# A change to a kernel

A Trainium2 kernel in raw Bass. Each change is traced through the code before it is run; then its result is given, and at the end why.

## The inputs

From the reference program:

~~~python
kernel_name = 'mk_perceiver_d2_seqx_r4_f9fba0'
~~~

The reference program's inputs, by name, type and shape:

~~~text
x: float32 [1, 256, 512]
ctx_2048: float32 [1, 4096, 512]
L0_xattn_Wq: float32 [512, 2048]
L0_xattn_Wk: float32 [512, 2048]
L0_xattn_Wv: float32 [512, 2048]
L0_xattn_Wo: float32 [2048, 512]
L0_attn_W_qkv: float32 [512, 1536]
L0_attn_W_out: float32 [512, 512]
L0_attn_b_out: float32 [512]
L0_ffn_W_up: float32 [512, 512]
L0_ffn_W_down: float32 [512, 512]
L0_ffn_W_gate: float32 [8, 512]
L0_ffn_W_expert: float32 [512, 512]
L1_xattn_W_qkv: float32 [1536, 512]
L1_xattn_W_o: float32 [512, 512]
L1_xattn_beta_q: float32 []
L1_xattn_beta_k: float32 []
L1_xattn_gate: float32 []
L1_xattn_log_tau: float32 []
L1_attn_W_qkv: float32 [512, 1536]
L1_attn_b_qkv: float32 [1536]
L1_attn_W_proj: float32 [512, 512]
L1_attn_b_proj: float32 [512]
L1_ffn_router_w: float32 [64, 512]
L1_ffn_w1: float32 [64, 192, 512]
L1_ffn_v1: float32 [64, 192, 512]
L1_ffn_w2: float32 [64, 192, 512]
~~~

## The kernel

This version passes the check below. Parts that the changes do not touch are left out, as marked.

~~~python
from contextlib import ExitStack
import numpy as np
import concourse.bass as bass
from concourse import mybir
F32 = mybir.dt.float32
F32R = mybir.dt.float32r
BF16 = mybir.dt.bfloat16
U32 = mybir.dt.uint32
ALU = mybir.AluOpType
ACT = mybir.ActivationFunctionType
AX = mybir.AxisListType
P = 128
# ... lines 13 to 17 left out
NCH = NKV // CH
CT = CH // P
XH, XHD = 16, 128
# ... lines 21 to 31 left out
NH = XH * NCH
# ... lines 33 to 41 left out
    def done(self, instruction):
        self.count += 1
        instruction.then_inc(self.sem, 1)
    def wait(self, e):
        e.wait_ge(self.sem, self.count)
def build(nc, a, out):
    ctx = ExitStack()
    with ctx:
# ... lines 50 to 77 left out
        own = Steps(vector_step)
# ... lines 79 to 112 left out
        HPQ = 4
        QW = HPQ * XHD
        QUADS = XH // HPQ
        LATE = XH - HPQ
# ... lines 117 to 131 left out
        MAX_PLACE = WV_PLACE + 4 * (2 * DT * QW + 2 * T + 2 * CH + D)
# ... lines 133 to 139 left out
        mx_late, = place(MAX_PLACE + 4 * 6 * T, ("mx_late", [P, CT, T], F32))
        esum_late, = place(MAX_PLACE, ("esum_late", [P, CT // 2, T], F32))
        oT_lo, mx_folded = place(MAX_PLACE + 4 * 3 * T, ("oT_lo", [P, T], F32R), ("mx_folded", [P, T], F32))
# ... lines 143 to 154 left out
        v_dram = nc.dram_tensor("v_dram", [XH, NCH, P, CT, 2, XHD], F32, kind="Internal").ap()
# ... lines 156 to 164 left out
        scored, s_stored, max_folded, max_ready, shifted, raised, e_rounded, e_split, e_summed = sems(
            "scored s_stored max_folded max_ready shifted raised e_rounded e_split e_summed")
# ... lines 167 to 173 left out
        for h in range(XH):
            qo_order += [("wo", h)] + ([("wq", h + 3)] if h + 3 < XH else [])
        qo_value = {which: 16 * (n + 1) for n, which in enumerate(qo_order)}
        SUMMED = XH - 2
        parts_order = [("wq", 0), ("wq", 1), ("wq", 2)]
        for h in range(1, XH - 2):
            parts_order += ([("wo", h - 1), ("o", h - 1)] if h <= LATE else []) + [("wq", h + 2)]
        parts_value = {which: n + 1 for n, which in enumerate(parts_order)}
        def q_bank(h):
            return banks[FIRST_Q_BANK if h < 2 else V_BANKS[0] if h < LATE + 2 else V_BANKS[1]]
# ... lines 184 to 189 left out
        def folded(h):
            return h - LATE + 1
        def k_place(n):
            return (k2_hi, k2_lo, V_BANKS[0]) if n > LATE * NCH + NCH and n % 2 else (k_hi, k_lo, K_BANK)
        def k_before(n):
            return n if n <= LATE * NCH + NCH else n - 1 if n > LATE * NCH + NCH + 1 else 0
        HALVES = (0, 1)
        def of_chunk(j, m=None):
            return slice(j * CT, (j + 1) * CT) if m is None else slice(j * CT + m * CT // 2, j * CT + (m + 1) * CT // 2)
        def reached(n, m=None):
            return n + 1 + (n > TAIL or n == TAIL and m != 0)
        def e_place(n):
            return e2_parts if n >= LATE * NCH and n % 2 else e_parts
# ... lines 203 to 212 left out
        def v_ring(n):
            late = n - LATE * NCH
# ... lines 215 to 217 left out
            turns = late // 2 if n < TAIL else (TAIL - LATE * NCH) // 2 * (b < 2) + (n - TAIL) // 4
            return (v_back, v_late, v_tail0, v_tail1)[b], v_in[b], 16 * (turns + 1 + (LATE * NCH if b == 0 else QUADS - 1 if b >= 2 else 0))
# ... lines 220 to 222 left out
        def half_at(h, j):
            g, step = h // HPQ, (h % HPQ, j)
            return g * 2 * DT + HALF_STEPS.index(step) if g < QUADS - 2 and step in HALF_STEPS else None
        def has_halves(h):
            return any(half_at(h, j) is not None for j in range(NCH))
# ... lines 228 to 233 left out
        def starts_quad(h):
            return h < LATE and h % HPQ == 0
        def units(h, j):
            if h >= LATE:
                return []
            s = h % HPQ * NCH + j
            first = (h // HPQ + 1) * KVT
            return [] if s == 0 else [first, first + 1] if s == 1 else [first + s]
        def sync_cross(e):
# ... lines 243 to 252 left out
            def load_wk(h):
                if h < XH:
# ... lines 255 to 300 left out
            for j in range(NCH):
                if 1 <= j < NCH - 2:
                    load_ctx(j + 2)
                for m in range(2):
# ... lines 305 to 307 left out
                    if i is not None:
                        spill_piece(i)
                    i = piece_at(j, m + 1)
                    if i is not None and (j > 0 or m == 1):
# ... lines 312 to 314 left out
            for h in range(XH):
                for j in range(NCH):
                    if j == 0:
# ... lines 318 to 321 left out
                        elif h < XH - 1:
                            e.wait_ge(q_projected, h + 2)
                            load_qo(qo_order.index(("wo", h - 1)))
                        if h == XH - 2:
# ... lines 326 to 328 left out
                    if j == 1 and h == XH - 1:
                        e.wait_ge(y_projected, h)
                        load_qo(qo_order.index(("wo", h)))
                    if j == NCH - 2 and has_halves(h):
                        load_wk(h + 2)
                    for u in units(h, j):
                        spill(u)
                    if j == 5 and 0 < h < XH - 1:
                        e.wait_ge(y_projected, h)
                        load_qo(qo_order.index(("wq", h + 2) if h + 2 < XH else ("wo", h)))
                    if half_at(h, j) is not None:
                        spill_half(half_at(h, j))
                    if half_at(h, j + 1) is not None:
                        load_half(h, half_at(h, j + 1))
        def tensor_cross(e):
            def project_q(h):
# ... lines 345 to 347 left out
                if h >= 2:
                    e.wait_ge(v_split, units(h - 2, NCH - 1)[0] if h < LATE + 2 else QUADS * KVT)
# ... lines 350 to 397 left out
            def weigh(h, j):
# ... lines 399 to 420 left out
                if h == XH - 1:
# ... lines 422 to 431 left out
            def finish_head(h):
# ... lines 433 to 435 left out
                if h >= SUMMED:
                    e.wait_ge(x_added, TT * (h - SUMMED + 1))
                    e.wait_ge(wqo_in, qo_value["wo", h])
                elif h >= LATE:
                    e.wait_ge(scaled, h + 1)
                    e.wait_ge(wqo_in, qo_value["wo", h])
                else:
                    e.wait_ge(qo_split, TT + parts_value["o", h])
                for i in range(TT):
                    tokens = slice(i * P, (i + 1) * P)
                    if h < LATE:
# ... lines 447 to 452 left out
                if h == XH - 1:
# ... lines 454 to 468 left out
            for h in range(LATE):
                for j in range(NCH):
# ... lines 471 to 477 left out
                    for u in units(h, j):
# ... lines 479 to 484 left out
            for h in range(LATE, XH - 1):
                for j in range(NCH):
# ... lines 487 to 494 left out
                    if j == NCH - 1 and h + 2 < XH:
                        project_q(h + 2)
            h = XH - 1
# ... lines 498 to 503 left out
        def scalar_cross(e):
# ... lines 505 to 549 left out
            def store_scores(h, j):
# ... lines 551 to 561 left out
                if n == NH - 1:
                    e.wait_ge(max_folded, XH)
# ... lines 564 to 569 left out
            def round_e(h, j, m=None):
                n = h * NCH + j
                if n > LATE * NCH + 1:
                    e.wait_ge(weighed, n - 1)
                elif n and n <= LATE * NCH:
# ... lines 575 to 594 left out
            for j in range(NCH):
# ... lines 596 to 604 left out
                if piece_at(j, 0) is not None:
# ... lines 606 to 615 left out
                if piece_at(j, 1) is not None:
                    round_piece(piece_at(j, 1))
            for h in range(LATE):
                for j in range(NCH):
                    if j == 0:
# ... lines 621 to 624 left out
                        for u in units(h, 0):
# ... lines 626 to 630 left out
                        continue
# ... lines 632 to 641 left out
                    for u in units(h, j):
                        round_v(u)
                    if half_at(h, j) is not None:
                        round_half(half_at(h, j))
                    if j == 3 and h:
                        round_qo("wo", h - 1)
# ... lines 648 to 650 left out
            for h in range(LATE, XH - 1):
# ... lines 652 to 660 left out
                for j in range(1, NCH):
# ... lines 662 to 668 left out
                    if j == 3 and h == LATE:
                        round_qo("wo", h - 1)
                        round_o(h - 1)
                    if j + 1 == NCH - 1 and h + 2 < XH:
                        round_wk(h + 2)
                        round_qo("wq", h + 2)
            h = XH - 1
            store_scores(h, NCH - 1)
            for m in HALVES:
                raise_scores(h, 0, m)
                round_e(h, 0, m)
            for j in range(1, NCH):
                raise_scores(h, j)
                round_e(h, j)
            e.wait_ge(sum_ready, h)
            e.wait_ge(weighed, NH + 1)
            e.copy(esum_t[:], banks[SUM_BANK][:, 0:T]).then_inc(sum_folded, 1)
        def vector_cross(e):
            def split_wk(h):
                e.wait_ge(wk_rounded, h + 1)
                e.tensor_tensor(wk_lo[:], wk_raw[:], wk_hi[:].bitcast(F32), ALU.subtract).then_inc(wk_split, 1)
            def split_wv(m):
                cs = WV_HALVES[m]
                e.wait_ge(wv_rounded, m + 1)
                e.tensor_tensor(wv_lo[:, cs], wv_first[:, cs], wv_hi[:, cs].bitcast(F32), ALU.subtract).then_inc(wv_split, 1)
            def split_piece(i):
                e.wait_ge(wv_rounded, i + 3)
                e.tensor_tensor(wv_piece[:, 1, :], wv_raw, wv_piece[:, 0, :].bitcast(F32), ALU.subtract).then_inc(wv_split, 1)
            def split_half(i):
                e.wait_ge(wv_rounded, halves_done(i + 1) + 1)
                e.tensor_tensor(wv_raw[:, HALF:].bitcast(F32R), wv_raw[:, HALF:], wv_raw[:, 0:HALF], ALU.subtract).then_inc(wv_split, 1)
            def split_q(h):
                e.wait_ge(q_rounded, h + 1)
                e.scalar_tensor_tensor(q_lo[:], q_bank(h)[:, 0:T], Q_SCALE, q_hi[:].bitcast(F32),
                                       ALU.mult, ALU.subtract).then_inc(q_split, 1)
            def split_x(i):
                tokens = slice(i * P, (i + 1) * P)
                e.wait_ge(ln_xT, i + 1)
                e.wait_ge(ln_xn, TT)
                e.tensor_tensor(xT_lo[:, :, tokens], twin[:, i * D:(i + 1) * D].rearrange("p (c t) -> p c t", c=DT),
                                xT_hi[:, :, tokens].bitcast(F32), ALU.subtract).then_inc(qo_split, 1)
            def split_qo(which, h):
                e.wait_ge(qo_rounded, parts_value[which, h])
                e.tensor_tensor(wqo_lo[:], wqo_raw[:], wqo_hi[:].bitcast(F32), ALU.subtract).then_inc(qo_split, 1)
            def split_o(h):
                e.wait_ge(qo_rounded, parts_value["o", h])
                e.tensor_tensor(oT_lo[:], oT[:], oT_hi[:].bitcast(F32), ALU.subtract).then_inc(qo_split, 1)
            def split_ctx(j):
                b, _ = landing[j]
                for n, cs in enumerate(CTX_HALVES if j == 0 else (slice(0, DT),)):
                    e.wait_ge(ctx_rounded, j + 2 if j else n + 1)
                    e.tensor_tensor(cT_lo[:, j, cs], ctx_raw[b][:, cs], cT_hi[:, j, cs].bitcast(F32),
                                    ALU.subtract).then_inc(ctx_split, 1)
            def split_k(h, j):
                n = h * NCH + j
                hi, lo, b = k_place(n)
                e.wait_ge(k_rounded, n + 1)
                e.tensor_tensor(lo[:], banks[b][:], hi[:].bitcast(F32), ALU.subtract).then_inc(k_split, 1)
            def keep_max(h, j):
                n = h * NCH + j
                Sj = S[:, j * CT:(j + 1) * CT, :]
                e.wait_ge(s_stored, n + 1)
                if h > LATE:
                    return keep_max_late(h, j)
                if j == 0 and h:
                    e.wait_ge(max_ready, h)
                for i in range(CT):
                    if j == 0 and i == 0:
                        continue
                    first = j == 0 and i == 1
                    if not first:
                        own.wait(e)
                    t = e.tensor_tensor(mx[:], Sj[:, 0] if first else mx[:], Sj[:, i], ALU.max)
                    if j < NCH - 1 or i < CT - 1:
                        own.done(t)
                if j == NCH - 1:
                    t.then_inc(max_folded, 1)
            def keep_max_late(h, j):
                if j == 0:
                    return
                Sj = S[:, j * CT:(j + 1) * CT, :]
                if j == 1:
                    e.wait_ge(max_folded, h)
                    if h == LATE + 1:
                        e.wait_ge(*v_spilled(QUADS * KVT - 2))
                        e.wait_ge(*v_spilled(QUADS * KVT - 1))
                    own.done(e.tensor_tensor(mx_late[:], S[:, 0:CT, :], Sj, ALU.max))
                else:
# ... lines 757 to 770 stand in the diff
                own.wait(e)
                e.tensor_tensor(mx_folded[:], mx_folded[:], mx_late[:, 0, :], ALU.max).then_inc(max_folded, 1)
            def shift(h, j, m=None):
                n = h * NCH + j
                Sj = S[:, of_chunk(j, m), :]
                if j == 0:
                    e.wait_ge(max_ready, h + 1)
                if n == NH - 1:
                    e.wait_ge(s_stored, NH)
                e.tensor_tensor(Sj, Sj, mrow[:].unsqueeze(1).to_broadcast([P, CT if m is None else CT // 2, T]), ALU.subtract).then_inc(shifted, 1)
            def sum_e(h, j):
                n = h * NCH + j
                Sj = S[:, j * CT:(j + 1) * CT, :]
                e.wait_ge(raised, n + 1)
                if j == 0:
                    if h:
                        e.wait_ge(sum_ready, h)
                    if h == LATE:
                        e.wait_ge(max_ready, h + 1)
                else:
                    e.wait_ge(e_summed, summed(h, j - 1))
                total = esum[:] if h < LATE else esum_late[:]
                parts = [Sj[:, i] for i in range(CT)] if h < LATE else [Sj[:, 0:2], Sj[:, 2:4]]
                if j == 0:
                    parts[0:2] = [(parts[0], parts[1])]
                for n, part in enumerate(parts):
                    if n:
                        own.wait(e)
                    l, r = part if j == 0 and n == 0 else (total, part)
                    t = e.tensor_tensor(total, l, r, ALU.add)
                    if n < len(parts) - 1:
                        own.done(t)
                t.then_inc(e_summed, 1)
            def split_e(h, j, m=None):
                n = h * NCH + j
                hi, lo = (e_place(n)[:, l, of_chunk(0, m), :] for l in range(2))
                e.wait_ge(e_rounded, reached(n, m))
                if n == 0:
                    e.wait_ge(*v_spilled(KVT - 3))
                e.tensor_tensor(lo, S[:, of_chunk(j, m), :], hi.bitcast(F32), ALU.subtract).then_inc(e_split, 1)
            def split_v(u):
                place_of, b = v_places(u)
                e.wait_ge(v_rounded, u + 1)
                e.tensor_tensor(place_of[:, :, 1, :].bitcast(F32R), banks[b][:].rearrange("p (q d) -> p q d", q=HPQ),
                                place_of[:, :, 0, :].bitcast(F32), ALU.subtract).then_inc(v_split, 1)
            def move_o(h):
                e.wait_ge(weighed, NCH * (h + 1))
                if h:
                    e.wait_ge(y_projected, h)
                e.tensor_reduce(oT[:], banks[O_BANK][:].rearrange("p (a t) -> p t a", t=T), AX.X, ALU.add).then_inc(o_moved, 1)
            def fold_sum(h):
# ... lines 822 to 830 stand in the diff
            def invert_sum(h):
                e.wait_ge(sum_ready, h + 1)
                if h > SUMMED:
                    e.wait_ge(x_added, TT * (h - SUMMED + 1))
                e.reciprocal(small[:, 0:TT], banks[O_BANK][:, T:T + TT]).then_inc(scaled, 1)
            def add_heads():
                e.wait_ge(x_in, 32)
                e.wait_ge(y_projected, SUMMED)
                for i in range(TT):
                    e.tensor_tensor(x[:, i, :], banks[Y_BANKS[i]][:], x[:, i, :], ALU.add).then_inc(x_added, 1)
            def add_tile(h, i):
                e.wait_ge(y_projected, h + 1)
                e.wait_ge(scaled, h + 1)
                e.scalar_tensor_tensor(x[:, i, :], banks[Y_BANKS[i]][:], small[:, i:i + 1], x[:, i, :],
                                       ALU.mult, ALU.add).then_inc(x_added, 1)
            def add_head(h):
                for i in range(TT):
                    add_tile(h, i)
            e.wait_ge(x_in, 16)
            for i in range(TT):
                norm_stats(e, 0, i)
            split_wk(0)
            for i in range(TT):
                norm_apply(e, 0, i, xn0)
            split_ctx(0)
            for i in range(TT):
                split_x(i)
            split_qo("wq", 0)
            split_wv(0)
            for j in range(NCH):
                split_k(0, j)
                if j == 0:
                    split_wv(1)
                    split_q(0)
                if j == NCH - 1:
                    split_wk(1)
                split_v(CT * j)
                keep_max(0, j)
                split_v(CT * j + 1)
                if piece_at(j, 0) is not None:
                    split_piece(piece_at(j, 0))
                if j + 1 < NCH:
                    split_ctx(j + 1)
                else:
                    shift(0, 0)
                if j == 2:
                    split_qo("wq", 1)
                split_v(CT * j + 2)
                if j == NCH - 1:
                    split_e(0, 0)
                split_v(CT * j + 3)
# ... lines 882 to 941 stand in the diff
                split_k(h + 1, 1)
                split_e(h, 1)
                sum_e(h, 1)
                shift(h, 2)
                for j in range(1, NCH):
                    if j + 2 < NCH:
# ... lines 948 to 961 stand in the diff
                        split_o(h - 1)
                    if j == 5 and h == XH - 2:
                        add_heads()
                    if j + 1 == NCH - 1 and h + 2 < XH:
                        split_wk(h + 2)
                        split_qo("wq", h + 2)
            h = XH - 1
            keep_last_max()
            move_o(h - 1)
            fold_sum(h - 1)
            own.done(e.tensor_scalar(ones_r[:], ident[:], 0.0, 1.0, ALU.mult, ALU.add))
            own.wait(e)
            for m in HALVES:
                shift(h, 0, m)
            invert_sum(h - 1)
            shift(h, 1)
            for m in HALVES:
                split_e(h, 0, m)
            for j in range(1, NCH):
                if j + 1 < NCH:
                    shift(h, j + 1)
                split_e(h, j)
            add_head(h - 1)
            move_o(h)
            invert_sum(h)
            xn1 = att_mem[0][5]
            for i in range(TT):
                add_tile(h, i)
                e.wait_ge(x_added, CROSS_DONE - TT + i + 1)
                norm_stats(e, 1, i)
            for i in range(TT):
                norm_apply(e, 1, i, xn1)
        def gpsimd_cross(e):
            def load_v(n):
                h, j = divmod(n, NCH)
                buf, sem, _ = v_ring(n)
                late = n - LATE * NCH
                last = h // HPQ * KVT + CT * (j + 1) - 1
                if n and late <= 0:
                    e.wait_ge(weighed, n)
                elif n - TAIL in (2, 3):
                    e.wait_ge(scored, NH)
                    e.wait_ge(k_projected, NH)
                elif n > TAIL + 1:
                    e.wait_ge(weighed, n - 3)
                elif late >= 2:
                    e.wait_ge(weighed, n - 1)
                else:
                    e.wait_ge(*v_spilled(KVT - 5)) if n == 0 else e.wait_ge(v_projected, QUADS * KVT)
                if last < KVT:
                    e.wait_ge(*v_spilled(last - 1))
                e.wait_ge(*v_spilled(last))
                e.dma_start(buf[:], v_dram[h, j].bitcast(F32R)).then_inc(sem, 16)
            def load_wv(g):
                e.wait_ge(v_projected, KVT * g)
                e.wait_ge(half_in, 16 * halves_done(2 * DT * (g - 1)))
                for m in range(2):
                    e.dma_start(wv_parts[:, :, 2 * m:2 * m + 2, :], wv_dram[g - 1, m].bitcast(F32R)).then_inc(v_in[2 + m], 16)
            def largest_score(h):
                e.wait_ge(max_folded, h + 1)
                if h:
                    e.wait_ge(shifted, NCH * h)
                e.partition_all_reduce(mrow[:], mx[:] if h <= LATE else mx_folded[:], P, bass.bass_isa.ReduceOp.max).then_inc(max_ready, 1)
            def add_sums(h):
                if h < LATE:
                    e.wait_ge(e_summed, summed(h, NCH - 1))
                else:
                    e.wait_ge(sum_folded, folded(h))
                if h:
                    e.wait_ge(scaled, h)
                e.partition_all_reduce(esum_t[:], esum[:] if h < LATE else mx[:], P, bass.bass_isa.ReduceOp.add).then_inc(sum_ready, 1)
            for h in range(XH):
                for j in range(NCH):
                    n = h * NCH + j
                    if h == 0 and j == 0:
                        largest_score(0)
                    if j == 0 and starts_quad(h) and h:
                        load_wv(h // HPQ + 1)
                    if h < LATE:
                        load_v(n)
                        if n == 0:
                            load_wv(1)
                    elif n == LATE * NCH:
                        load_v(n)
                        load_v(n + 1)
                    elif n < TAIL:
                        load_v(n + 1)
                    elif n == TAIL:
                        load_v(n + 2)
                        load_v(n + 3)
                        largest_score(h)
                        load_v(n + 1)
                    elif n + 3 < NH:
# ... lines 1055 to 1063 stand in the diff
        SHG = P // SHD
        RING = 2 * SHG
        def att_memory(tag):
            return place(
                WORK, (f"{tag}w_qkv", [P, 3, DT, D], F32), (f"{tag}w_out", [P, DT, D], F32), (f"{tag}b_out", [P, D], F32),
                (f"{tag}b_qk", [P, 8], F32), (f"{tag}b_v", [P, D], F32), (f"{tag}xn", [P, TT, D], F32),
                (f"{tag}qkT", [P, 8, T], F32), (f"{tag}v", [P, TT, D], F32), (f"{tag}q8", [P, 4, T], BF16), (f"{tag}k8", [P, 4, T], BF16),
                (f"{tag}v8", [P, TT, D], F32), (f"{tag}eT", [P, RING, TT * T], F32), (f"{tag}inv", [P, T], F32),
                (f"{tag}mx", [P, 2, TT, SHG], F32), (f"{tag}rest", [P, TT, SHG], F32), (f"{tag}sc", [P, 32], F32))
        att_mem = (att_memory("l0_"), att_memory("l1_"))
        w_gate, w_router = place(WORK + 82 * KB, ("w_gate", [P, DT, NE0], F32), ("w_router", [P, DT, E], F32))
        negs, negsT, ones_bf, ident_bf, ones_32 = place(
            WORK + 82 * KB + 4 * (DT * NE0 + DT * E), ("negs", [P, 2, TT, P], BF16), ("negsT", [P, 2, T], BF16),
            ("ones_bf", [P, P], BF16), ("ident_bf", [P, P], BF16), ("ones_32", [P, SHD], F32))
        att_w_in = sems("att_wq_in att_wk_in att_wv_in")
        att_wout_in, att_b_in = sems("att_wout_in att_b_in")
        ATT_B, ATT_W = (16, 64), (16, 48)
        qk_projected, qk_moved, av_projected, av_moved = sems("qk_projected qk_moved av_projected av_moved")
        mag_found, mag_max, quant_scaled, quant_mag, quant_val, quant_done = sems(
            "mag_found mag_max quant_scaled quant_mag quant_val quant_done")
        as_done, as_max, as_negs, as_turned, as_moved, as_doneT, as_raised, as_summed, as_weighed, ao_moved = sems(
            "as_done as_max as_negs as_turned as_moved as_doneT as_raised as_summed as_weighed ao_moved")
        att_out, = sems("att_out")
        W_BANK = twin[:, D:2 * D]
        def row_bank(r):
            return banks[r % 3][:]
        def turned_bank(r):
            return banks[3 + r][:] if r < 3 else twin[:, 0:D]
        def sum_bank(f):
            return W_BANK[:, T:2 * T] if f < 2 else banks[(0, 5)[f - 2]][:, 0:T]
        def value_bank(f):
            return W_BANK[:, 0:T] if f < 3 else banks[4][:, 0:T]
        def qk_bank(k, n):
            return banks[n][:] if k == 0 or n in (0, 2) else (banks[3][:], twin[:, 0:D])[n // 2]
        def v_bank(k, i):
            return banks[4 + i][:] if k == 0 or i == 0 else W_BANK
        OUT_OF = (banks[2], banks[1])
        QK_ORDER = ((1, 3, 5, 7), (1, 5, 3, 7))
        def head_rows(r):
            return slice(SHD * r, SHD * (r + 1))
        def project_qk(e, k, features, lo, hi):
            w = att_mem[k][0]
            for f in features:
                if f % 4 == 0:
                    e.wait_ge(att_w_in[f // 4], ATT_W[k])
                t = matmuls(e, qk_bank(k, f // 2)[:, f % 2 * T + lo:f % 2 * T + hi],
                            [(w[:, f // 4, c, f % 4 * P:(f % 4 + 1) * P], xT[:, c, lo:hi]) for c in range(DT)])
                if f % 2 and hi == T:
                    t.then_inc(qk_projected, 1)
        def project_values(e, k, i):
            w = att_mem[k][0]
            e.wait_ge(att_w_in[2], ATT_W[k])
            e.wait_ge(ln_xT, TT * (1 if k == 0 else 4) + i + 1)
            matmuls(e, v_bank(k, i), [(xT[:, c, i * P:(i + 1) * P], w[:, 2, c, :]) for c in range(DT)]).then_inc(av_projected, 1)
        def gpsimd_attention(e, k):
            e.memset(negs[:], 0.0).then_inc(consts_set, 1)
            if k == 0:
                e.memset(ones_bf[:], 1.0).then_inc(consts_set, 1)
                e.memset(ones_32[:], 1.0).then_inc(consts_set, 1)
                e.wait_ge(consts_set, IDENT_SET)
                e.tensor_copy(ident_bf[:], ident[:]).then_inc(consts_set, 1)
        def sync_attention(e, k):
            w, w_out, b_out, b_qk, b_v = att_mem[k][:5]
            tag = ("l0_", "l1_")[k]
            for n in range(3):
                if k == 0:
                    e.wait_ge(e_split, reached(TAIL + 2 * n + 1))
                else:
                    e.wait_ge(att_w_in[n], 32)
                    e.wait_ge(p_turns, NCH * (n // 2 + 1))
                e.dma_start(w[:, n], a[tag + "wqkv"][:, :, n * D:(n + 1) * D]).then_inc(att_w_in[n], 16)
            if k == 0:
                e.wait_ge(e_split, reached(NH - 1))
            e.dma_start(w_out[:], a[tag + "wout"]).then_inc(att_wout_in, 16)
            if k == 0:
                e.wait_ge(x_added, CROSS_DONE)
            e.dma_start(b_out[:], a[tag + "bout"].partition_broadcast(P)).then_inc(att_b_in, 16)
            if k == 1:
                e.dma_start(b_qk[:], a["l1_bqk"]).then_inc(att_b_in, 16)
                e.dma_start(b_v[:], a["l1_bv"].partition_broadcast(P)).then_inc(att_b_in, 16)
# ... lines 1144 to 1340 left out
        def vector_attention(e, k):
            _, _, b_out, _, b_v, xn, qkT, v, q8, k8, v8, _, inv, mx, rest, sc = att_mem[k]
            tensors = (qkT[:, 0:4, :], qkT[:, 4:8, :], v[:])
            def largest(n):
# ... lines 1345 to 1348 left out
                e.tensor_reduce(sc[:, 10 + n:11 + n], tensors[n], AX.XY, ALU.max, apply_absolute_value=True).then_inc(mag_found, 1)
# ... lines 1350 to 1367 left out
            def maxima(f, heads):
# ... lines 1369 to 1371 left out
                for r in heads:
                    e.tensor_reduce(mx[:, f % 2, :, r], row_bank(r).rearrange("p (n t) -> p n t", n=TT), AX.X, ALU.max).then_inc(as_max, 1)
# ... lines 1374 to 1456 left out
        landed = {"w_up": (wk_in, 16 * XH + 16), "w_down": (wv_in, 16 * (halves_done(2 * DT * (QUADS - 2)) + 1)), "w_exp": (wqo_in, 16 * len(qo_order) + 16),
# ... lines 1458 to 1515 left out
        def vector_ffn(e):
            def weights(i):
# ... lines 1518 to 1527 left out
                own.done(e.tensor_reduce(g3[:, o + 16:o + 17], g3[:, o + 14:o + 16], AX.X, ALU.add))
# ... lines 1529 to 1750 left out
        def vector_memory(e):
# ... lines 1752 to 1779 left out
            def best_of_tile(i):
                e.wait_ge(m_kept, NCH * (i + 1))
                own.done(e.tensor_reduce(best(i, 10), cand[:, i, :].rearrange("p (n k) -> p n k", k=8)[:, :, 7], AX.X, ALU.max))
# ... lines 1783 to 1802 left out
            def mask_tile(i):
# ... lines 1804 to 1808 left out
                own.done(e.tensor_reduce(best(i, 14), sums4[:, i, :], AX.X, ALU.add))
# ... lines 1810 to 1894 left out
        VALUES_IN = [max(value for _, sem, value in map(v_ring, range(NH)) if sem is v_in[n]) for n in range(N_ROWS)]
# ... lines 1896 to 1967 left out
        def tensor_moe(e):
            def gather(c):
# ... lines 1970 to 1972 left out
                for i in range(TT):
                    if c == 0:
                        e.wait_ge(sel_made, i + 1)
                    for part in (xn_hi, xn_lo):
                        t = e.matmul(gather_bank(c), part[:, i, cols], sel[:, 0, i, :], start=(i == 0 and part is xn_hi),
                                     stop=(i == TT - 1 and part is xn_lo))
# ... lines 1979 to 2041 left out
            def spread_out(p):
                e.wait_ge(y_split, p + 1)
                e.wait_ge(selT_made, p + 1)
                for i in range(TT):
                    for part in (y_hi, y_lo):
                        t = e.matmul(banks[OUT_BANKS[i]][:], selT[:, p % 2, i * P:(i + 1) * P], part[:, p % 2, :],
                                     start=(p == 0 and part is y_hi), stop=(p == PAIRS - 1 and part is y_lo))
# ... lines 2049 to 2148 left out
        def vector_moe(e):
# ... lines 2150 to 2159 left out
            def move_gates(g):
# ... lines 2161 to 2167 left out
                for s, rows in enumerate(halves):
                    e.tensor_reduce(gs[rows, g % 2, :], found[rows, :, s:2 * EPP:EPP], AX.X, ALU.add).then_inc(gates_moved, 1)
# ... lines 2170 to 2308 left out
def kernel(**inputs):
# ... lines 2310 to 2313 left out
    heads = lambda w: w.reshape(DT, P, XH, XHD).transpose(2, 1, 0, 3)
# ... lines 2315 to 2318 left out
    laid = {
        "x": i["x"][0].reshape(TT, P, D).transpose(1, 0, 2),
        "ctxT": width_tiles(ctx.T), "ctx": ctx.reshape(KVT, P, D).transpose(1, 0, 2),
        "wq": heads(i["L0_xattn_Wq"]), "wk": heads(i["L0_xattn_Wk"]), "wv": i["L0_xattn_Wv"].reshape(DT, P, XH // 4, 4 * XHD).transpose(2, 1, 0, 3),
        "wo": i["L0_xattn_Wo"].reshape(XH, XHD, D),
# ... lines 2324 to 2343 left out
~~~

## The check

Each version is built for the chip and then run in the instruction-level simulator with its race detector on. The run must end, and the outputs must be finite and agree with the reference within bounds. A version can fail by a data race, a semaphore race, a deadlock, NaN or inf, wrong values, a read of memory that it has not written, or a refusal by the build. The simulator fills memory that was never written with NaN and refuses most reads of bytes that still belong to an earlier tile.

## Change 1, to the kernel above

~~~diff
--- before.py
+++ after.py
@@ -757,14 +757,17 @@
                     own.wait(e)
                     own.done(e.tensor_tensor(mx_late[:], mx_late[:], Sj, ALU.max))
                 if j == NCH - 1:
-                    own.wait(e)
                     e.wait_ge(max_ready, h)
                     e.wait_ge(y_projected, h - 1)
-                    e.tensor_reduce(mx_folded[:], mx_late[:].rearrange("p a t -> p t a"), AX.X, ALU.max).then_inc(max_folded, 1)
+                    fold_max().then_inc(max_folded, 1)
+            def fold_max():
+                own.wait(e)
+                own.done(e.tensor_tensor(mx_late[:, 0:2], mx_late[:, 0:2], mx_late[:, 2:4], ALU.max))
+                own.wait(e)
+                return e.tensor_tensor(mx_folded[:], mx_late[:, 0], mx_late[:, 1], ALU.max)
             def keep_last_max():
-                own.wait(e)
                 e.wait_ge(max_ready, XH - 1)
-                own.done(e.tensor_reduce(mx_folded[:], mx_late[:].rearrange("p a t -> p t a"), AX.X, ALU.max))
+                own.done(fold_max())
                 own.wait(e)
                 e.wait_ge(scored, NH)
                 own.done(e.tensor_reduce(mx_late[:, 0, :], twin[:].rearrange("p (a t) -> p t a", t=T), AX.X, ALU.max))
@@ -822,9 +825,10 @@
                 e.wait_ge(e_summed, summed(h, NCH - 1))
                 to = esum_t if h == SUMMED else mx
                 e.tensor_tensor(to[:], esum_late[:, 0], esum_late[:, 1], ALU.add).then_inc(sum_folded, 1)
-            def scale_o(h):
+            def invert_row(h):
                 e.wait_ge(sum_ready, h + 1)
                 own.done(e.reciprocal(esum_t[:], esum_t[:]))
+            def scale_o(h):
                 own.wait(e)
                 e.wait_ge(o_moved, h + 1)
                 e.tensor_tensor(oT[:], oT[:], esum_t[:], ALU.mult).then_inc(scaled, 1)
@@ -882,60 +886,60 @@
                 if piece_at(j, 1) is not None:
                     split_piece(piece_at(j, 1))
             for h in range(LATE):
-                for j in range(NCH):
-                    if j == 0:
-                        split_q(h + 1)
-                        if h:
-                            keep_max(h, NCH - 1)
-                            move_o(h - 1)
-                        split_k(h + 1, 0)
-                        if h:
-                            shift(h, 0)
-                        for u in units(h, 0):
-                            split_v(u)
-                        shift(h, 1)
-                        sum_e(h, 0)
-                        if h:
-                            split_e(h, 0)
-                        continue
-                    if j == 1:
-                        sum_e(h, 1)
-                        split_k(h + 1, 1)
-                        shift(h, 2)
+                split_q(h + 1)
+                if h:
+                    keep_max(h, NCH - 1)
+                    move_o(h - 1)
+                split_k(h + 1, 0)
+                if h:
+                    shift(h, 0)
+                shift(h, 1)
+                for u in units(h, 0):
+                    split_v(u)
+                if h:
+                    split_e(h, 0)
+                sum_e(h, 0)
+                split_k(h + 1, 1)
+                shift(h, 2)
+                split_e(h, 1)
+                keep_max(h + 1, 0)
+                for u in units(h, 1):
+                    split_v(u)
+                sum_e(h, 1)
+                for j in range(2, NCH):
                     split_e(h, j)
-                    keep_max(h + 1, j - 1)
-                    if j > 1:
+                    if j == 4 and h:
+                        split_qo("wo", h - 1)
+                        split_o(h - 1)
+                    if j in (3, 4, 5):
                         split_k(h + 1, j)
+                        shift(h, j + 1)
+                    else:
                         if j + 1 < NCH:
                             shift(h, j + 1)
+                        split_k(h + 1, j)
                     if j == NCH - 1:
                         split_wk(h + 2)
-                    if j == 1:
-                        for u in units(h, j):
-                            split_v(u)
-                        sum_e(h, 2)
-                    else:
-                        if j + 1 < NCH:
-                            sum_e(h, j + 1)
-                        for u in units(h, j):
-                            split_v(u)
+                    keep_max(h + 1, j - 1)
+                    for u in units(h, j):
+                        split_v(u)
+                    if j == 3 and h:
+                        scale_o(h - 1)
+                    sum_e(h, j)
                     if half_at(h, j) is not None:
                         split_half(half_at(h, j))
                     if j == 2 and h:
-                        scale_o(h - 1)
-                    if j == 3 and h:
-                        split_qo("wo", h - 1)
-                        split_o(h - 1)
+                        invert_row(h - 1)
                     if j == NCH - 2:
                         split_qo("wq", h + 2)
             for h in range(LATE, XH - 1):
                 split_q(h + 1)
                 keep_max(h, NCH - 1)
                 move_o(h - 1)
+                split_k(h + 1, 0)
                 if h > LATE:
                     fold_sum(h - 1)
                 shift(h, 0)
-                split_k(h + 1, 0)
                 shift(h, 1)
                 split_e(h, 0)
                 sum_e(h, 0)
@@ -948,14 +952,15 @@
                         shift(h, j + 2)
                     if j + 1 < NCH:
                         sum_e(h, j + 1)
-                    if j in (1, NCH - 2):
+                    if j == 1:
                         split_k(h + 1, j + 1)
                     keep_max(h + 1, j - 1)
                     if j + 1 < NCH:
                         split_e(h, j + 1)
-                        if j not in (1, NCH - 2):
+                        if j > 1:
                             split_k(h + 1, j + 1)
                     if j == 2:
+                        invert_row(h - 1)
                         scale_o(h - 1)
                     if j == 3 and h == LATE:
                         split_qo("wo", h - 1)
@@ -1055,9 +1060,7 @@
                         load_v(n + 3)
                     if h and j == 0 and n != TAIL:
                         largest_score(h)
-                    if j == NCH - 1 and h < LATE:
-                        add_sums(h)
-                    if j == 0 and LATE < h < XH - 1:
+                    if j == 1 and 0 < h < XH - 1:
                         add_sums(h - 1)
         CROSS_DONE = TT * 3
         ATT_ADDED, FFN_ADDED, MEMORY_ADDED, MOE_ADDED = (CROSS_DONE, CROSS_DONE + 3 * TT), CROSS_DONE + TT, CROSS_DONE + 2 * TT, CROSS_DONE + 4 * TT
~~~

### Trace

1. The diff, hunk by hunk.
- Head maximum: two `tensor_reduce` calls over `mx_late` become `fold_max()`, two `tensor_tensor` maxima through `mx_late[:, 0:2]` into `mx_folded`, with `own` steps.
- `scale_o` is cut into `invert_row` (waits `sum_ready`, inverts `esum_t`) and `scale_o` (multiplies `oT`, increments `scaled`).
- Vector loop, `h < LATE`: reordered. `split_e(h, 0)` now stands before `sum_e(h, 0)`; `sum_e(h, j)` moves from step j-1 to step j; `invert_row` is at j = 2, `scale_o` at j = 3, `split_qo("wo")`/`split_o` at j = 4.
- Vector loop, late heads: `split_k(h + 1, 0)` before `fold_sum` and `shift(h, 0)`; `split_k(h + 1, 7)` after `split_e(h, 7)`; `invert_row` beside `scale_o`.
- Gpsimd: `add_sums(h - 1)` at j = 1 for 0 < h < XH - 1.

2. Sizes. XH = 16, HPQ = 4, LATE = 12, SUMMED = 14. The slices `Sj[:, 0:2], Sj[:, 2:4]` give CT = 4. Each head of a quad takes NCH units, and the steps `j == 5` and `NCH - 2` agree with NCH = 8.

3. Does `fold_max` read unfinished data? In `keep_max_late(h, 7)` the last maximum into `mx_late` carries `own.done`. `fold_max` starts with `own.wait`, writes `mx_late[:, 0:2]` from slots 0:2 and 2:4, marks it done, waits, then writes `mx_folded` from slots 0 and 1. The first operation is in place at identical addresses. The second is guarded, as the Trainium skill (VectorE, DRAIN) says a same-engine read after write needs a semaphore. The result is the maximum of four slots, as before.

4. Is `mx_folded` still being read? The wait `max_ready >= h` stands before the fold, and `largest_score(h - 1)` raises it. In `keep_last_max`, `max_ready >= XH - 1` stands too. There `own.done(fold_max())` and `own.wait` come before the reduce into `mx_late[:, 0, :]`, so that overwrite follows the read. All operands are F32 in SBUF, with at most three dimensions, on VectorE. Closed.

5. Counts of `sum_ready`. Old: `add_sums` 0 to 11 at j = 7 of their own head, then 12 and 13 at j = 0 of heads 13 and 14. New: heads 1 to 14 at j = 1 give 0 to 13. The same fourteen calls in the same order.

6. Can `esum` be overwritten before the reduction reads it? `sum_e(h, 0)` holds `e.wait_ge(sum_ready, h)`, which is `add_sums(h - 1)` complete. For h = 1 that is 1, for h = 12 it is 12. `esum_late` is first written at h = 12 after the same wait. `esum_t` is written by `add_sums(h - 1)` after `scaled >= h - 1`, raised by `scale_o(h - 2)`, its last reader. Ordered.

7. Does moving `add_sums` close a cycle? At h = 1, j = 1, gpsimd first runs `load_v(9)`, waiting `weighed >= 9`, so `weigh(1, 0)` must finish. VectorE holds at `sum_e(1, 0)` for `sum_ready >= 1`. The new order puts `split_e(1, 0)` before it, so the operand of `weigh(1, 0)` is delivered first. Under the old order of those two calls this would have stuck. For a middle head, 6, the numbers are 49 and 6 with the same shape.

8. At h = 12, j = 1, gpsimd runs `load_v(98)`: late = 2, wait `weighed >= 97`, which is `weigh(12, 0)`. VectorE has `split_e(h, 0)` before `sum_e(h, 0)`. At h = 14, `load_v(114)` waits 113, again chunk 0 of the head. One thing remains: whether TensorE asks for `k_split` of (h + 1, 1) before `weigh(h, 0)`. Those TensorE lines are left out; nothing printed puts it so.

9. The sums come one step later for h < 12. Does a score store wait on them too early? `keep_max(h + 1, j - 1)` at step j needs the store of (h + 1, j - 1), whose old contents were summed by `sum_e(h, j - 1)`, issued at step j-1. For j = 2 that is `sum_e(h, 1)`, before the loop; for j = 7, `sum_e(h, 6)`. `keep_max(h + 1, 0)` follows `sum_e(h, 0)`. Each of the eight sums is issued once, in order, so the `e_summed` values hold.

10. `invert_row` and `scale_o` one step apart: `own.wait` in `scale_o` takes the current total, which includes the inversion and any maxima and sums between. `esum_t` has no writer in between, since `add_sums(h)` waits `scaled >= h`, raised only by `scale_o(h - 1)`.

11. ScalarE rounds `wo` at j = 3 of head h, and `o` in the lines just after, which are left out. `o` needs the scaled `oT`. VectorE reaches `scale_o(h - 1)` at j = 3 after `split_e(h, 3)`, `split_k(h + 1, 3)`, `keep_max(h + 1, 2)` and the units of step 3. The printed `round_v` stands before `round_qo("wo", h - 1)`, so VectorE can get there. `split_qo`/`split_o` at j = 4 then find `qo_rounded`, still in the order wo, o, wq of `parts_order`.

12. `split_e(h, 4)` now stands before `split_o(h - 1)`. Its rounding waits on `weighed` (value left out), so TensorE must not place `finish_head(h - 1)` before the weighing that rounding needs. That placement is left out; no printed line contradicts the new order.

13. Late heads: `split_k(h + 1, 0)` before `shift(h, 0)` needs ScalarE to round that K before `raise_scores(h, 0)`. ScalarE's late prologue is left out. The early heads already had `split_k(h + 1, 0)` before `shift(h, 0)`. At j = 6, `split_k(h + 1, 7)` after `split_e(h, 7)` repeats the order of j = 2 to 5. `fold_sum(h - 1)` still precedes `sum_e(h, 0)`, which overwrites `esum_late`, and gpsimd's `add_sums` reads `mx` only after `sum_folded`.

14. `keep_max(h + 1, 0)` writes `mx` from its second operation on, after `max_ready >= h + 1`, met since `shift(h, 0)`. `shift` calls touch chunks whose `s_stored` VectorE saw in `keep_max`, but for the last chunk of the last head, where `shift` waits for `s_stored` itself. The semaphores keep their sources, and no new semaphore race is seen.

15. Forecast. No race or wrong value is found in the printed lines. The riskiest new access is the reduction of `esum` into `esum_t` during the next head, closed by `e.wait_ge(sum_ready, h)` in `sum_e` and `e.wait_ge(scaled, h)` in `add_sums`. The cycle it might form is broken by `split_e(h, 0)` standing first. The residual risk is a deadlock with the unprinted TensorE and ScalarE orders. A pass is expected.

Verdict before the run: it passes the check (chance of passing: 77 in 100).

### Result

The version deadlocked.

~~~text
DeadlockException: Deadlock detected!
simulate(): machine quiescent with 10 timeline(s) still parked — deadlock:
  Core 0: DVE waits for ACT, ACT waits for SP, SP waits for DVE.
  The program has branches, so an instruction said to be still to come may never run.
  Core 0: DVE is stuck at I-9871 (TensorTensor, kernel.py:817): v_rounded (Sem144) is 43 and must be >= 44. ACT I-14160 (TensorCopy, kernel.py:588) would add 1, but ACT is stuck at it; 84 more instructions would add to it.
  Core 0: ACT is stuck at I-14160 (TensorCopy, kernel.py:588): spilled0 (Sem116) is 416 and must be >= 432. SP I-17346 (DMACopy, kernel.py:290) would add 16, but comes 1 instruction after I-17344, where SP is stuck; 85 more instructions would add to it.
  Core 0: SP is stuck at I-17344 (DMACopy, kernel.py:281): wv_split (Sem125) is 8 and must be >= 9. DVE I-9885 (TensorTensor, kernel.py:699) would add 1, but comes 8 instructions after I-9871, where DVE is stuck; 9 more instructions would add to it.
  Core 0: PE is stuck at I-1399 (EventSemaphore, just before kernel.py:35): k_split (Sem133) is 20 and must be >= 21. DVE I-9893 (TensorTensor, kernel.py:726) would add 1, but comes 12
~~~

## Trying a fix

DVE stands in `split_v(43)`: with KVT = 32 and NCH = 8, `units` gives 43 at h = 1, j = 3. It needs ACT's rounding, which waits for `spilled0` >= 432. SP would add that one instruction later but waits for `wv_split` >= 9, and DVE holds 8. The adder named, `split_half` at j = 3, comes after the stuck `split_v`. SP's missing split is likely that of (1, 1); `HALF_STEPS` is left out. The old vector loop skipped `split_half` only at j = 0, through `continue`. The change unrolls j = 1 and starts the loop at `range(2, NCH)`, losing that step's `split_half`, while SP and ACT still serve it. The PE line is cut after "comes 12". A repair must restore the split, most plainly in the unrolled step; lowering SP's count would spill an unsplit half.

~~~diff
--- before.py
+++ after.py
@@ -907,4 +907,6 @@
                     split_v(u)
                 sum_e(h, 1)
+                if half_at(h, 1) is not None:
+                    split_half(half_at(h, 1))
                 for j in range(2, NCH):
                     split_e(h, j)
~~~

Every half step from j = 1 on gets its split again, so `wv_split` can reach 9 before `split_v(43)`, and SP can go on to the spill that ACT awaits. The split follows the units and the sum, as in the loop body, and ahead of all of step 2. The count returns to that of the passing kernel. What remains is a second cycle hidden behind this one, through left-out TensorE or ScalarE orders; a pass is more likely. Chance of passing: 87 in 100.

The patched version passed the check.

The pass confirms that the dropped `split_half` of step 1 was the fault and that no second fault hid behind it in this check; the patched version was not run on a chip. That `HALF_STEPS` holds a step with j = 1 was a guess at a left-out line, which the pass bears out. The patch cures the fault. It gives up no part of the change and adds no wait beyond those of the old step 1.

## Why change 1 failed

The deciding rule comes from the code: each counted wait needs its increment. Before the change, one loop body made the call for each j after 0, under the same test of `half_at(h, j)` that SP and ScalarE use, so VectorE and ScalarE skipped only j = 0, and all three engines agreed on every step with j of 1 or more that `HALF_STEPS` may hold. A chip would be harmed too: the Trainium skill's page on debugging hangs names an unsatisfiable set of semaphore waits as a usual cause.

The trace in hindsight. No step visited `split_half`. Step 1 listed some of the moved calls of the early loop but not the one lost with old step 1. Step 9 counted the eight `sum_e` calls, and the other calls of the loop went uncounted. Step 11 then said of `scale_o(h - 1)` at j = 3 that "VectorE can get there"; in head 1 it never did, for it stuck in front of that call, at the `split_v` of the unit of step 3. Step 11 looked at the order of ScalarE's calls and not at what its rounding awaits from SP.

Two slips had no part in the failure. Step 1 says that `sum_e(h, j)` moves from step j-1 to step j, which holds only from j = 2 on: `sum_e(h, 0)` and `sum_e(h, 1)` stay in steps 0 and 1. Step 14 says that `keep_max(h + 1, 0)` writes `mx` from its second operation on; the loop only skips i = 0, so its first instruction already writes `mx`, after the wait for `max_ready`.

`HALF_STEPS` is left out, so whether it holds a step with j = 1 was not certain before the run; the missing partner call was plain and deserved a finding. Step 15 placed the leftover deadlock risk in unprinted TensorE and ScalarE orders, but the fault was on VectorE, in printed lines. Step 7's arithmetic stands.

To carry over. When an iteration is peeled out of a loop, list every call that the old body made for that index, conditional ones included, and find each in the new code, then compare with the loops on the other engines that test the same condition.
